# A change to a kernel

A Trainium2 kernel in Tile for eight cores. Each change is traced through the code before it is run; then its result is given, and at the end why.

## The inputs

From the reference program:

~~~python
kernel_name = 'mk_cond_resid_d1_seqx_r2_7e819d'
_drawn_inputs = setup_float32
def setup_float32(seed: int=0):
    np.random.seed(seed)
    _w = jnp.asarray
    def _rec_inputs():
        import jax
        import jax.numpy as jnp
        _rk = jax.random.key(0)
        x = -0.000125 + 0.9999 * jax.random.normal(jax.random.fold_in(_rk, 1), (8, 512, 512), jnp.float32)
        _lenS = 512 - jax.random.randint(jax.random.fold_in(_rk, 7), (8,), 0, max(1, 512 // 4) + 1, jnp.int32)
        _lenS2 = 512 - jax.random.randint(jax.random.fold_in(_rk, 8), (8,), 0, max(1, 512 // 4) + 1, jnp.int32)
        cond_1024 = -0.00493535 + 1.00056 * jax.random.normal(jax.random.fold_in(_rk, 11), (8, 512), jnp.float32)
        return (x, cond_1024)
    x, cond_1024 = _rec_inputs()
    def _L0_cond_setup():
        import jax, jax.numpy as jnp
        import numpy as np
        import math
        N, T, D, H = (64, 256, 512, 512)
        def lstm_forward(x, h0, Wx, Wh, b):
            Hd = h0.shape[1]
            xW = jnp.einsum('ntd,dg->ntg', x, Wx) + b
            c0 = jnp.zeros_like(h0)
            def step(carry, xw_t):
                prev_h, prev_c = carry
                a = xw_t + prev_h @ Wh
                i = jax.nn.sigmoid(a[:, :Hd])
                f = jax.nn.sigmoid(a[:, Hd:2 * Hd])
                o = jax.nn.sigmoid(a[:, 2 * Hd:3 * Hd])
                g = jnp.tanh(a[:, 3 * Hd:])
                next_c = f * prev_c + i * g
                next_h = o * jnp.tanh(next_c)
                return ((next_h, next_c), next_h)
            (_, _), hs = jax.lax.scan(step, (h0, c0), jnp.swapaxes(xW, 0, 1))
            return jnp.swapaxes(hs, 0, 1)
        key = jax.random.key(0)
        k1, k2, k3, k4 = jax.random.split(key, 4)
        x = jax.random.normal(k1, (N, T, D), dtype=jnp.float32)
        h0 = jax.random.normal(k2, (N, H), dtype=jnp.float32)
        Wx = jax.random.normal(k3, (D, 4 * H), dtype=jnp.float32) / math.sqrt(D)
        Wh = jax.random.normal(k4, (H, 4 * H), dtype=jnp.float32) / math.sqrt(H)
        b = jnp.zeros((4 * H,), dtype=jnp.float32)
        return {'x': x, 'h0': h0, 'Wx': Wx, 'Wh': Wh, 'b': b}
    _L0_cond_all = _L0_cond_setup()
    _L0_cond_in = {k: v for k, v in _L0_cond_all.items() if k in ('Wx', 'Wh', 'b')}
    del _L0_cond_all
    return {'x': x, 'cond_1024': cond_1024, 'L0_cond_Wx': _L0_cond_in['Wx'], 'L0_cond_Wh': _L0_cond_in['Wh'], 'L0_cond_b': _L0_cond_in['b']}
def setup_float32(seed=0):
    import zlib
    import numpy as np
    out = dict(_drawn_inputs(seed))
    spreads = {'L0_cond_b': (0.0, 0.1)}
    factors = {}
    for name, (base, spread) in spreads.items():
        noise = np.random.default_rng([zlib.crc32(name.encode()), seed]).standard_normal(out[name].shape)
        drawn = base * np.exp(spread * noise) if base else spread * noise
        out[name] = jnp.asarray(drawn.astype(out[name].dtype))
    for name, factor in factors.items():
        out[name] = (out[name] * factor).astype(out[name].dtype)
    return out
def setup_inputs():
    return {k: jnp.asarray(v).astype(jnp.bfloat16) for k, v in setup_float32(0).items()}
~~~

## The kernel

This version passes the check below.

~~~python
import concourse.bass as bass
import concourse.tile as tile
from concourse import mybir, replica_groups as rg
BF = mybir.dt.bfloat16
F32 = mybir.dt.float32
I32 = mybir.dt.int32
AF = mybir.ActivationFunctionType
OP = mybir.AluOpType
AX = mybir.AxisListType
ET = mybir.EngineType
N, T, D, H = 8, 512, 512, 512
W = 14
L = 10
S = 50
K = W + L
PB = 4
SH = 7
NJ = 52
Q = (0, 1, 3, 2)
PH = (8, 9, 0, 1, 2, 3, 6, 7, 4, 5)
GROUPS = tuple((k,) for k in range(W, K))
THR = 2.0 ** -6
assert K - 1 + L * (S - 1) >= T
def input_shard_spec():
    return {"x": (("core_a", "core_b", "hbm"), None, None)}
def sequential(tc, ins, x, out):
    nc = tc.nc
    cond, Wx, Wh, b = (ins[k] for k in ("cond_1024", "L0_cond_Wx", "L0_cond_Wh", "L0_cond_b"))
    with (
        tc.sbuf_pool(name="sq", bufs=1) as const,
        tc.sbuf_pool(name="sqw", bufs=2) as work,
        tc.psum_pool(name="sqp", bufs=1) as psp,
    ):
        wx = const.tile([128, 4, 2048], BF, name="swx")
        wh = const.tile([128, 4, 2048], BF, name="swh")
        nc.sync.dma_start(out=wx[:], in_=Wx[:, :].rearrange("(k p) c -> p k c", p=128))
        nc.scalar.dma_start(out=wh[:], in_=Wh[:, :].rearrange("(k p) c -> p k c", p=128))
        brow = const.tile([16, 128], BF, name="sbrow")
        nc.sync.dma_start(out=brow[:], in_=b[:].rearrange("(t p) -> t p", p=128))
        crow = const.tile([N, 512], BF, name="scrow")
        nc.scalar.dma_start(out=crow[:], in_=cond[:, :])
        ident = const.tile([128, 128], BF, name="sid")
        nc.gpsimd.memset(ident[:], 0.0)
        nc.gpsimd.affine_select(out=ident[:], in_=ident[:], compare_op=OP.not_equal, fill=1.0,
                                base=0, pattern=[[-1, 128]], channel_multiplier=1)
        pb = psp.tile([128, 16], F32, name="spb")
        nc.tensor.matmul(pb[:], brow[:], ident[0:16, 0:16], start=True, stop=True)
        bT = const.tile([128, 16], F32, name="sbT")
        nc.vector.tensor_copy(bT[:], pb[:])
        def transposed(dst, src):
            pt = psp.tile([128, 4, N], F32, name="spt")
            for k in range(4):
                nc.tensor.matmul(pt[:, k, :], src[:, k * 128 : k * 128 + 128], ident[0:N, 0:N], start=True, stop=True)
            nc.vector.tensor_copy(dst[:], pt[:])
        h = const.tile([128, 4, N], BF, name="sh")
        c = const.tile([128, 4, N], F32, name="sc")
        transposed(h, crow)
        nc.vector.memset(c[:], 0.0)
        with tc.For_i(0, T, 1) as t:
            xr = work.tile([N, D], BF, name="sxr")
            nc.sync.dma_start(out=xr[:], in_=x[:, bass.ds(t, 1), :].rearrange("n t d -> (n t) d"))
            xT = work.tile([128, 4, N], BF, name="sxT")
            transposed(xT, xr)
            ps = psp.tile([128, 16, N], F32, name="sps")
            for u in range(16):
                for k in range(4):
                    nc.tensor.matmul(ps[:, u, :], wx[:, k, u * 128 : u * 128 + 128], xT[:, k, :],
                                     start=(k == 0), stop=False)
                for k in range(4):
                    nc.tensor.matmul(ps[:, u, :], wh[:, k, u * 128 : u * 128 + 128], h[:, k, :],
                                     start=False, stop=(k == 3))
            ga = work.tile([128, 16, N], F32, name="sga")
            nc.vector.tensor_tensor(ga[:], ps[:], bT[:].unsqueeze(2).to_broadcast([128, 16, N]), OP.add)
            gs = work.tile([128, 16, N], F32, name="sgs")
            nc.scalar.activation(gs[:, 0:12], ga[:, 0:12], AF.Sigmoid)
            nc.scalar.activation(gs[:, 12:16], ga[:, 12:16], AF.Tanh)
            nc.vector.tensor_tensor(c[:], gs[:, 4:8], c[:], OP.mult)
            ig = work.tile([128, 4, N], F32, name="sig")
            nc.vector.tensor_tensor(ig[:], gs[:, 0:4], gs[:, 12:16], OP.mult)
            nc.vector.tensor_tensor(c[:], c[:], ig[:], OP.add)
            th = work.tile([128, 4, N], F32, name="sth")
            nc.scalar.activation(th[:], c[:], AF.Tanh)
            nc.vector.tensor_tensor(h[:], gs[:, 8:12], th[:], OP.mult)
            py = psp.tile([N, 4, 128], F32, name="spy")
            for k in range(4):
                nc.tensor.matmul(py[:, k, :], h[:, k, :], ident[:], start=True, stop=True)
            yo = work.tile([N, D], BF, name="syo")
            nc.vector.tensor_tensor(yo[:], py[:].rearrange("p k d -> p (k d)"), xr[:], OP.add)
            nc.scalar.dma_start(out=out[:, bass.ds(t, 1), :].rearrange("n t d -> (n t) d"), in_=yo[:])
def kernel(tc, ins, outs):
    nc = tc.nc
    out = outs[0]
    with (
        tc.sbuf_pool(name="const", bufs=1) as const,
        tc.sbuf_pool(name="work", bufs=3) as work,
        tc.psum_pool(name="pg", bufs=1) as pg,
        tc.psum_pool(name="pp", bufs=4) as pp,
    ):
        with tc.manual_schedule():
            cnt, xall = segments(tc, ins, out, const, work, pg, pp)
        flag = nc.values_load(cnt[:], min_val=0, max_val=1024, skip_runtime_bounds_check_because="a count of 1024 entries")
    with tc.If(flag > 0):
        sequential(tc, ins, xall, out)
def segments(tc, ins, out, const, work, pg, pp):
    nc = tc.nc
    x, cond, Wx, Wh, b = (ins[k] for k in ("x", "cond_1024", "L0_cond_Wx", "L0_cond_Wh", "L0_cond_b"))
    wx = [const.tile([128, 4, 512], BF, name=f"wx{q}") for q in range(4)]
    wh = [const.tile([128, 4, 512], BF, name=f"wh{k}") for k in range(4)]
    xs = const.tile([NJ, L, D], BF, name="xs")
    xT = const.tile([128, L, 4, NJ], BF, name="xT")
    xw1 = const.tile([128, 16, PB, NJ], BF, name="xw1")
    xw2 = [const.tile([128, 16, NJ], BF, name=f"xw2{f}") for f in range(PB, SH)]
    xws = const.tile([128, 16, L - SH, NJ], BF, name="xws")
    wz = const.tile([128, 256], BF, name="wz")
    ident = const.tile([128, 128], BF, name="ident")
    brow = const.tile([16, 128], BF, name="brow")
    crow = const.tile([1, 512], BF, name="crow")
    bT = const.tile([128, 16], F32, name="bT")
    tmp = const.tile([1, 1], F32, name="tmp")
    def psum():
        return pp.tile([128, 512], F32, name="pre")
    def nrow(f):
        return (T - 1 - f) // L + 1
    def wxv(q):
        return Wx[:, Q[q] * 512 : Q[q] * 512 + 512].rearrange("(k p) c -> p k c", p=128)
    def whv(k):
        return Wh[k * 128 : k * 128 + 128, :].rearrange("p (q c) -> p q c", q=4)
    nc.vector.memset(wz[:], 0.0)
    nc.vector.memset(tmp[:], 0.0)
    xo = x[:, :, :].rearrange("o t d -> (o t) d")
    nc.sync.dma_start(out=xs[0:48], in_=xo[0 : 48 * L, :].rearrange("(j f) d -> j f d", f=L))
    nc.sync.dma_start(out=xs[48:51], in_=xo[48 * L : 51 * L, :].rearrange("(j f) d -> j f d", f=L))
    nc.sync.dma_start(out=xs[51:52, 0 : T - 51 * L, :], in_=xo[51 * L : T, :].rearrange("(o f) d -> o f d", o=1))
    nc.scalar.activation(tmp[:], tmp[:], AF.Sigmoid)
    nc.sync.dma_start(out=wx[0][:, :, 0:256], in_=wxv(0)[:, :, 0:256])
    nc.scalar.dma_start(out=brow[:], in_=b[:].rearrange("(t p) -> t p", p=128))
    apid = nc.scalar.partition_id()
    nc.scalar.dma_start(out=crow[:], in_=cond[bass.ds(apid, 1), :])
    nc.sync.dma_start(out=wx[0][:, :, 256:512], in_=wxv(0)[:, :, 256:512])
    for q in (2, 1, 3):
        nc.sync.dma_start(out=wx[q][:], in_=wxv(q))
    for k in range(4):
        nc.sync.dma_start(out=wh[k][:], in_=whv(k))
    pid = nc.sync.partition_id()
    xloc = nc.dram_tensor("xloc", [T, D], BF)
    xall = nc.dram_tensor("xall", [N, T, D], BF)
    nc.gpsimd.memset(ident[:], 0.0)
    nc.gpsimd.affine_select(out=ident[:], in_=ident[:], compare_op=OP.not_equal, fill=1.0, base=0,
                            pattern=[[-1, 128]], channel_multiplier=1)
    nc.gpsimd.memset(xT[:, PH.index(2) : PH.index(2) + PB - 2, :, NJ - 1 : NJ], 0.0)
    nc.gpsimd.memset(xws[:, :, :, 0:1], 0.0)
    snap_h = const.tile([128, 4, S], BF, name="snap_h")
    snap_c = const.tile([128, 4, S], F32, name="snap_c")
    nseg = {k: min(S, (T - k) // L + 1) for g in GROUPS for k in g}
    widths = [(len(g) - 1) * S + nseg[g[-1]] + (W - 1 if i == 0 else 0) for i, g in enumerate(GROUPS)]
    E0 = len(GROUPS[0]) * S
    xg = [const.tile([w, 512], BF, name=f"xg{i}") for i, w in enumerate(widths[:-2])]
    hist = [const.tile([128, 4, len(g) * S + (W - 1 if i == 0 else 0)], BF, name=f"hist{i}") for i, g in enumerate(GROUPS)]
    ysb = [const.tile([w, 512], BF, name=f"y{i}") for i, w in enumerate(widths)]
    every = [const.tile([w, 8, 512], BF, name=f"every{i}") for i, w in enumerate(widths)]
    for i, g in enumerate(GROUPS[:-2]):
        for par, k in enumerate(g):
            nc.sync.dma_start(out=xg[i][par * S : par * S + nseg[k]],
                              in_=xo[k - 1 : k - 1 + L * (nseg[k] - 1) + 1 : L, :])
        if i == 0:
            nc.sync.dma_start(out=xg[0][E0 : widths[0]], in_=xo[0 : W - 1, :])
    nc.sync.dma_start(out=xloc[:, :], in_=xo)
    flg = const.tile([128, 1], F32, name="flg")
    flgs = const.tile([128, 8], F32, name="flgs")
    dif = const.tile([128, 2, 4, S - 1], F32, name="dif")
    ind = const.tile([128, 8], BF, name="ind")
    ones = const.tile([128, 1], BF, name="ones")
    cntf = const.tile([1, 1], F32, name="cntf")
    cnt = const.tile([1, 1], I32, name="cnt")
    nc.gpsimd.memset(ones[:], 1.0)
    def transposes(fs, eng):
        n, p, r = len(fs), PH.index(fs[0]), min(nrow(f) for f in fs)
        ps = psum()[:, 0 : n * 4 * r].rearrange("p (f k c) -> p f k c", f=n, k=4)
        for i, f in enumerate(fs):
            for k in range(4):
                nc.tensor.matmul(ps[:, i, k], xs[0:r, f, k * 128 : k * 128 + 128], ident[0:r, 0:r], start=True, stop=True)
        eng(xT[:, p : p + n, :, 0:r], ps)
    def vcopy(dst, src):
        nc.vector.tensor_copy(dst, src)
    def acopy(dst, src):
        nc.scalar.copy(dst, src)
    def unit(fs, q):
        n, p, r = len(fs), PH.index(fs[0]), nrow(fs[0])
        ps = psum()[:, 0 : n * 4 * r].rearrange("p (m f c) -> p m f c", m=4, f=n)
        for m in range(4):
            for k in range(4):
                nc.tensor.matmul(ps[:, m], wx[q][:, k, m * 128 : m * 128 + 128], xT[:, p : p + n, k, 0:r],
                                 start=(k == 0), stop=(k == 3))
        return fs, q, ps
    def unit_ev(fs, q, ps):
        for i, f in enumerate(fs):
            r = nrow(f)
            dst = xws[:, q * 4 : q * 4 + 4, f - SH, 1 : 1 + r] if f >= SH else xw2[f - PB][:, q * 4 : q * 4 + 4, 0:r]
            bias = bT[:, q * 4 : q * 4 + 4].unsqueeze(2).to_broadcast([128, 4, r])
            if q == 2:
                nc.vector.scalar_tensor_tensor(dst, ps[:, :, i], 2.0, bias, OP.mult, OP.add)
            else:
                nc.vector.tensor_tensor(dst, ps[:, :, i], bias, OP.add)
    def bulk(q, m):
        u, p, r = q * 4 + m, PH.index(0), NJ
        ps = psum()[:, 0 : PB * r].rearrange("p (f c) -> p f c", f=PB)
        for k in range(4):
            nc.tensor.matmul(ps, wx[q][:, k, m * 128 : m * 128 + 128], xT[:, p : p + PB, k, :],
                             start=(k == 0), stop=(k == 3))
        dst = xw1[:, u, :, 0:r]
        if m % 2:
            nc.scalar.activation(dst, ps, AF.Identity, bias=bT[:, u : u + 1], scale=2.0 if q == 2 else 1.0)
        elif q == 2:
            nc.vector.tensor_scalar(dst, ps, 2.0, bT[:, u : u + 1], OP.mult, OP.add)
        else:
            nc.vector.tensor_scalar(dst, ps, bT[:, u : u + 1], None, OP.add)
    warm = psum()
    for _ in range(15):
        nc.tensor.matmul(warm[:, 0:256], wz[:, 0:128], wz[:], start=True, stop=True)
    transposes([8, 9], acopy)
    transposes([0, 1], vcopy)
    transposes([2, 3], acopy)
    pb = psum()
    nc.tensor.matmul(pb[:, 0:16], brow[:], ident[0:16, 0:16], start=True, stop=True)
    nc.vector.tensor_copy(bT[:, 0:8], pb[:, 0:8])
    nc.vector.tensor_scalar(bT[:, 8:12], pb[:, 12:16], 2.0, None, OP.mult)
    nc.vector.tensor_copy(bT[:, 12:16], pb[:, 8:12])
    transposes([6, 7], vcopy)
    sa = [const.tile([128, 4, S], F32, name=f"sa{q}") for q in range(4)]
    sb = [const.tile([128, 4, 2, S], F32, name=f"sb{q}") for q in range(4)]
    c0 = const.tile([128, 4, S], F32, name="c0")
    h0 = const.tile([128, 4, S], BF, name="h0")
    def early_a(q, f):
        nc.scalar.activation(sa[q][:], xws[:, q * 4 : q * 4 + 4, f - SH, 0:S], AF.Sigmoid)
    def early_b(q):
        nc.scalar.activation(sb[q][:], xws[:, q * 4 : q * 4 + 4, 1:3, 0:S], AF.Sigmoid)
    def scale(k):
        nc.vector.tensor_scalar(wh[k][:, 3], wh[k][:, 3], 2.0, None, OP.mult)
    unit_ev(*unit((8, 9), 0))
    for m in range(4):
        bulk(0, m)
    early_b(0)
    unit_ev(*unit((8, 9), 2))
    unit_ev(*unit((7,), 0))
    unit_ev(*unit((7,), 2))
    early_b(2)
    early_a(0, 7)
    early_a(2, 7)
    bulk(2, 0)
    nc.vector.scalar_tensor_tensor(sb[0][:], sb[2][:], -0.5, sb[0][:], OP.add, OP.mult)
    nc.vector.scalar_tensor_tensor(sa[0][:], sa[2][:], -0.5, sa[0][:], OP.add, OP.mult)
    bulk(2, 1)
    unit_ev(*unit((8, 9), 1))
    early_b(1)
    nc.gpsimd.tensor_tensor(c0[:], sb[1][:, :, 0], sa[0][:], OP.mult)
    nc.gpsimd.tensor_tensor(sa[1][:], c0[:], sb[0][:, :, 0], OP.add)
    nc.gpsimd.tensor_tensor(sa[2][:], sb[1][:, :, 1], sa[1][:], OP.mult)
    nc.gpsimd.tensor_tensor(c0[:], sa[2][:], sb[0][:, :, 1], OP.add)
    for m in range(2, 4):
        bulk(2, m)
    unit_ev(*unit((9,), 3))
    early_a(3, 9)
    for m in range(4):
        bulk(1, m)
    pc = psum()
    for k in range(4):
        nc.tensor.matmul(pc[:, k : k + 1], crow[:, k * 128 : k * 128 + 128], ident[0:1, 0:1], start=True, stop=True)
    nc.scalar.activation(sb[3][:, :, 0], c0[:], AF.Tanh, scale=2.0)
    nc.vector.tensor_copy(h0[:, :, 0:1], pc[:, 0:4].unsqueeze(2))
    scale(0)
    scale(1)
    nc.vector.tensor_tensor(h0[:, :, 1:S], sa[3][:, :, 1:S], sb[3][:, :, 0, 1:S], OP.mult)
    nc.gpsimd.memset(c0[:, :, 0:1], 0.0)
    transposes([4, 5], acopy)
    bulk(3, 0)
    scale(2)
    for m in range(1, 4):
        bulk(3, m)
    scale(3)
    gates = [pg.tile([128, 4, S], F32, name=f"ps{m}") for m in range(4)]
    def xw_add(k, ms=range(4)):
        a, f = divmod(k - 1, L)
        c0 = a + (1 if f >= SH else 0)
        src = xw1[:, :, f] if f < PB else (xw2[f - PB][:] if f < SH else xws[:, :, f - SH])
        src = src.rearrange("p (q m) c -> p q m c", q=4)
        for m in ms:
            nc.tensor.matmul(gates[m][:], ident, src[:, :, m, c0 : c0 + S], start=True, stop=False,
                             skip_group_check=True)
    BLOCKS = ((0, 0), (1, 0), (2, 0), (3, 0), (0, 1), (1, 1), (2, 1), (0, 2), (0, 3), (1, 2), (1, 3), (2, 2), (2, 3),
              (3, 1), (3, 2), (3, 3))
    FIRST = ((0, 0), (1, 0), (0, 1), (1, 1), (2, 0), (2, 1), (3, 0), (0, 2), (0, 3), (1, 2), (1, 3), (2, 2), (2, 3),
             (3, 1), (3, 2), (3, 3))
    def wh_blocks(k, hp):
        for m, kk in BLOCKS if k > 1 else FIRST:
            if k == 1 and kk == 0 and m > 1:
                xw_add(1, (m,))
            for q in range(4):
                nc.tensor.matmul(gates[m][:, q, :], wh[kk][:, Q[q], m * 128 : m * 128 + 128], hp[:, kk, :],
                                 start=False, stop=(kk == 3), skip_group_check=True)
    state = {"h": h0, "c": c0}
    def cell(k, other_work, tail_work=lambda half: None):
        cp = state["c"]
        if k == W - 1:
            ht, ct = snap_h, snap_c
        else:
            ct = work.tile([128, 4, S], F32, name="c")
            if k < W:
                ht = work.tile([128, 4, S], BF, name="h")
            else:
                i = [k in g for g in GROUPS].index(True)
                par = GROUPS[i].index(k)
                ht = hist[i][:, :, par * S : par * S + S]
        gs = [work.tile([128, 4, S], F32, name=f"gs{m}") for m in range(4)]
        th = [work.tile([128, S], F32, name=f"th{m}") for m in range(4)]
        ig = [work.tile([128, S], F32, name=f"ig{m}") for m in range(4)]
        fc = [work.tile([128, S], F32, name=f"fc{m}") for m in range(4)]
        def a_gates(m, lo, hi):
            nc.scalar.activation(gs[m][:, lo:hi], gates[m][:, lo:hi], AF.Sigmoid)
        def a_th(m):
            nc.scalar.activation(th[m][:], ct[:, m], AF.Tanh, scale=2.0)
        def v_ig(m):
            nc.vector.scalar_tensor_tensor(ig[m][:], gs[m][:, 2], -0.5, gs[m][:, 0], OP.add, OP.mult)
        def v_add(m):
            nc.vector.tensor_tensor(ct[:, m], fc[m][:], ig[m][:], OP.add)
        def v_h(m):
            nc.vector.tensor_tensor(ht[:, m], gs[m][:, 3], th[m][:], OP.mult)
        a_gates(0, 0, 3)
        a_gates(1, 0, 4)
        a_gates(2, 0, 4)
        a_gates(0, 3, 4)
        a_gates(3, 0, 3)
        for m in range(4):
            nc.gpsimd.tensor_tensor(fc[m][:], gs[m][:, 1], cp[:, m], OP.mult)
        for fn, m in ((v_ig, 0), (v_ig, 1), (v_add, 0), (v_ig, 2), (v_add, 1), (v_ig, 3)):
            fn(m)
        other_work()
        a_th(0)
        a_gates(3, 3, 4)
        for fn, m in ((a_th, 1), (v_h, 0), (v_add, 2)):
            fn(m)
        tail_work(0)
        for fn, m in ((a_th, 2), (v_add, 3), (a_th, 3), (v_h, 1), (v_h, 2), (v_h, 3)):
            fn(m)
        tail_work(1)
        state["h"], state["c"] = ht, ct
    def y_x(i, lo, hi):
        aa, ff = divmod(GROUPS[i][0] - 1, L)
        yp = psum()
        nc.tensor.matmul(yp[0 : widths[i], lo:hi], ident[0 : widths[i] + aa, aa : aa + widths[i]],
                         xs[0 : widths[i] + aa, ff, lo:hi], start=True, stop=False, skip_group_check=True)
        return yp
    def y_h(i, yp, start, chunks=range(4)):
        for kk in chunks:
            nc.tensor.matmul(yp[0 : widths[i], kk * 128 : kk * 128 + 128], hist[i][:, kk, 0 : widths[i]], ident,
                             start=start, stop=start or kk == chunks[-1], skip_group_check=True)
    def y_store(i, first=0):
        for par, kk in enumerate(GROUPS[i]):
            n = nseg[kk]
            for lo, hi in ((0, 48), (48, n)):
                nc.sync.dma_start(
                    out=out[first:N, kk - 1 + L * lo : kk - 1 + L * (hi - 1) + 1 : L, :].rearrange("n j d -> j n d"),
                    in_=every[i][par * S + lo : par * S + hi, first:N])
        if i == 0:
            nc.sync.dma_start(out=out[:, 0 : W - 1, :].rearrange("n j d -> j n d"),
                              in_=every[i][E0 : widths[i]])
    def y_store_own(i):
        k, n = GROUPS[i][0], nseg[GROUPS[i][0]]
        nc.sync.dma_start(out=out[0:1, k - 1 : k - 1 + L * (n - 1) + 1 : L, :].rearrange("o j d -> (o j) d"),
                          in_=ysb[i][0:n])
    with tc.collective(replica_groups=[list(range(8))], shared_outs=[flgs[:], xall[:, :, :]] + [e[:] for e in every],
                       sems=len(GROUPS) + 4) as cc:
        def y_send(i):
            return cc.remote_dma_broadcast_einops(every[i][:], ysb[i][:], remote_sem=cc.sems[i],
                                                  repeat="R p f -> S p R f")
        def y_send_first(i, more=lambda: None):
            for arm in tc.SwitchCoreId([ET.Pool], n=128):
                lead = arm.logical - arm.logical % 8
                to = [rg.logical_to_physical_core_id(lead + r, arm.node_id_4) for r in range(8)]
                pa = rg.CoreAddress.from_physical(to[0])
                masks = [rg.get_dma_mask_from_physical(p, to[0]) for p in to]
                if arm.logical > lead:
                    r, mask = arm.logical - lead, masks[arm.logical - lead]
                    parts = 16 // mask.bit_count()
                    cuts = [widths[i] // 2 * p for p in range(parts)] + [widths[i]]
                    for lo, hi in zip(cuts, cuts[1:]):
                        cc.remote_dma(every[i][lo:hi, r, :], ysb[i][lo:hi, :], remote_sem=cc.sems[i],
                                      pid=pa.pnc, routing_id=pa.rid, dma_engine_mask=mask, local_sem=cc.sems[i + 4])
                    cc.wait_inc(cc.sems[i + 4], 16, acquire_for_writing=[ysb[i][:]])
                more()
                if arm.logical == lead:
                    cc.wait_inc(cc.sems[i], 7 * 16, acquire=[every[i][:]])
        def y_recv(i, inc):
            cc.wait_inc(cc.sems[i], inc, acquire=[every[i][:]])
            y_store(i)
        xw_add(1, range(2))
        late = [((f,), q) for f in range(PB, SH) for q in range(4)] + [((7,), 1), ((7,), 3), ((8,), 3)]
        last = {g[-1]: i for i, g in enumerate(GROUPS)}
        pend, incs = {}, {}
        for k in range(1, K):
            hp = state["h"]
            wh_blocks(k, hp)
            def other_work():
                if 2 <= k <= W:
                    e0 = E0 + k - 2
                    nc.gpsimd.tensor_copy(hist[0][:, :, e0 : e0 + 1], hp[:, :, 0:1])
            ev = [unit(*late.pop(0)) for _ in range(3 if k < 3 else 2) if late]
            i = last.get(k - 1)
            if i is not None:
                pend[i] = psum() if k < K - 1 else y_x(i, 0, 512)
                y_h(i, pend[i], k < K - 1)
            if k == K - 1:
                ytail = [y_x(i + 1, lo, lo + 256) for lo in (0, 256)]
            def tail_work(half):
                lo = 256 * half
                nc.scalar.copy(ysb[i][:, lo : lo + 256], pend[i][0 : widths[i], lo : lo + 256])
            if k == K - 1:
                cell(k, other_work, tail_work)
            else:
                cell(k, other_work)
                xw_add(k + 1)
            for e in ev:
                unit_ev(*e)
            if i is not None:
                if k < K - 1:
                    nc.vector.tensor_tensor(ysb[i][:], pend[i][0 : widths[i]], xg[i][:], OP.add)
                if k < K - 1:
                    incs[i] = y_send(i)
                else:
                    y_send_first(i)
            if k == 4:
                incx = cc.remote_dma_broadcast_einops(xall[:, :, :].flatten(), xloc[:, :].flatten(),
                                                      remote_sem=cc.sems[len(GROUPS) + 1], repeat="R c -> S (R c)")
            i = last.get(k - 2)
            if i is not None and k < K - 1:
                y_recv(i, incs[i])
        fh, fcs = state["h"], state["c"]
        nc.gpsimd.tensor_tensor(dif[:, 1], fcs[:, :, 0 : S - 1], snap_c[:, :, 1:S], OP.subtract)
        i = len(widths) - 1
        for lo, eng in ((0, nc.scalar.copy), (2, nc.vector.tensor_copy)):
            yp = ytail[lo // 2]
            y_h(i, yp, False, range(lo, lo + 2))
            ev = eng(ysb[i][:, lo * 128 : lo * 128 + 256], yp[0 : widths[i], lo * 128 : lo * 128 + 256])
        nc.vector.tensor_tensor(dif[:, 0], fh[:, :, 0 : S - 1], snap_h[:, :, 1:S], OP.subtract)
        nc.vector.tensor_reduce(flg[:], dif[:].rearrange("p a b c -> p (a b c)"), AX.X, OP.max,
                                apply_absolute_value=True)
        def flag_send():
            incs["f"] = cc.remote_dma_broadcast_einops(flgs[:], flg[:], remote_sem=cc.sems[len(GROUPS)], repeat="R p f -> S p (R f)")
        y_send_first(i, flag_send)
        cc.wait_inc(cc.sems[len(GROUPS) + 1], incx, acquire=[xall[:, :, :]])
        cc.wait_inc(cc.sems[i - 2], incs[i - 2], acquire=[every[i - 2][:]])
        with tc.If(pid == 0):
            y_store(i - 2)
            y_store_own(i - 1)
            y_store(i - 1, 1)
            y_store_own(i)
            y_store(i, 1)
        cc.wait_inc(cc.sems[len(GROUPS)], incs["f"], acquire=[flgs[:]])
    nc.vector.tensor_scalar(ind[:], flgs[:], THR, None, OP.is_gt)
    pf = psum()
    nc.tensor.matmul(pf[0:1, 0:8], ones[:], ind[:], start=True, stop=True)
    nc.vector.tensor_reduce(cntf[:], pf[0:1, 0:8], AX.X, OP.add)
    nc.vector.tensor_copy(cnt[:], cntf[:])
    return cnt, xall
~~~

## The check

Each version is built for the chip and then run in the instruction-level simulator with its race detector on. The run must end, and the outputs must be finite and agree with the reference within bounds. A version can fail by a data race, a semaphore race, a deadlock, NaN or inf, wrong values, a read of memory that it has not written, or a refusal by the build. The simulator fills memory that was never written with NaN and refuses most reads of bytes that still belong to an earlier tile. Tile gives a tile its slot at its first write; tiles of one tag take their slots in the order in which the code first writes them, while other ready work may be reordered; a deadlock over slots is found when the kernel is built. The race detector takes semaphore waits and drains, with what follows from them, as order. Queue order serves between TensorE's matmuls and transposes, except in the row-tile case below; on another engine it does not order a compute instruction's write after an earlier compute instruction's read, whatever the distance. It also counts as data races, when nothing orders them, two engines on one PSUM bank and 32-partition quadrant, reads included; two matmuls from different row tiles of one tiling mode into one bank and quadrant; and two Pool instructions in which different Q7 cores both read or both write the same 16 partitions, the cores being counted from each operand's start partition. A wait on an engine's compute instruction covers its earlier compute instructions. Most reads of SBUF or PSUM bytes last written under another tensor's name are refused, padding included.

## Change 1, to the kernel above

~~~diff
--- before.py
+++ after.py
@@ -298,7 +298,7 @@
                 nc.tensor.matmul(gates[m][:, q, :], wh[kk][:, Q[q], m * 128 : m * 128 + 128], hp[:, kk, :],
                                  start=False, stop=(kk == 3), skip_group_check=True)
     state = {"h": h0, "c": c0}
-    def cell(k, other_work, tail_work=lambda half: None):
+    def cell(k, other_work, tail_work=lambda: None):
         cp = state["c"]
         if k == W - 1:
             ht, ct = snap_h, snap_c
@@ -338,10 +338,9 @@
         a_gates(3, 3, 4)
         for fn, m in ((a_th, 1), (v_h, 0), (v_add, 2)):
             fn(m)
-        tail_work(0)
+        tail_work()
         for fn, m in ((a_th, 2), (v_add, 3), (a_th, 3), (v_h, 1), (v_h, 2), (v_h, 3)):
             fn(m)
-        tail_work(1)
         state["h"], state["c"] = ht, ct
     def y_x(i, lo, hi):
         aa, ff = divmod(GROUPS[i][0] - 1, L)
@@ -385,7 +384,6 @@
                     for lo, hi in zip(cuts, cuts[1:]):
                         cc.remote_dma(every[i][lo:hi, r, :], ysb[i][lo:hi, :], remote_sem=cc.sems[i],
                                       pid=pa.pnc, routing_id=pa.rid, dma_engine_mask=mask, local_sem=cc.sems[i + 4])
-                    cc.wait_inc(cc.sems[i + 4], 16, acquire_for_writing=[ysb[i][:]])
                 more()
                 if arm.logical == lead:
                     cc.wait_inc(cc.sems[i], 7 * 16, acquire=[every[i][:]])
@@ -406,18 +404,20 @@
             ev = [unit(*late.pop(0)) for _ in range(3 if k < 3 else 2) if late]
             i = last.get(k - 1)
             if i is not None:
-                pend[i] = psum() if k < K - 1 else y_x(i, 0, 512)
+                if k < K - 1:
+                    pend[i] = psum()
                 y_h(i, pend[i], k < K - 1)
             if k == K - 1:
                 ytail = [y_x(i + 1, lo, lo + 256) for lo in (0, 256)]
-            def tail_work(half):
-                lo = 256 * half
-                nc.scalar.copy(ysb[i][:, lo : lo + 256], pend[i][0 : widths[i], lo : lo + 256])
+            def tail_work():
+                nc.scalar.copy(ysb[i][:], pend[i][0 : widths[i], 0:512])
             if k == K - 1:
                 cell(k, other_work, tail_work)
             else:
                 cell(k, other_work)
                 xw_add(k + 1)
+            if k == K - 2:
+                pend[i + 1] = y_x(i + 1, 0, 512)
             for e in ev:
                 unit_ev(*e)
             if i is not None:
~~~

### Trace

1. The hunks in order.
 - `cell` takes a `tail_work` without an argument.
 - `cell` calls it once, after `v_add(2)`, and the second call after the last `v_h` goes.
 - `y_send_first` loses `cc.wait_inc(cc.sems[i + 4], 16, acquire_for_writing=[ysb[i][:]])`. This touches sems 12 and 13 and tiles `ysb[8]` and `ysb[9]`.
 - `pend[i]` is made with `psum()` only for k < K-1.
 - `tail_work` becomes one copy of 512 columns from PSUM to `ysb[i]`.
 - At k == K-2, `pend[i + 1] = y_x(i + 1, 0, 512)` is issued after `xw_add(k + 1)`. This touches tag `pre` with 4 slots, plus `ident` and `xs`.

2. Are the calls consistent? For k < 23, `cell(k, other_work)` uses the default `lambda: None`, and `tail_work()` passes nothing. At k = 23 the closure takes no argument either. No call with `half` remains. The signatures agree.

3. Does `pend[8]` exist before k = 23 reads it? GROUPS is (14,) to (23,), so `last[14]` = 0 and `last[23]` = 9. At k = 15, `i` = 0 and `pend[0] = psum()`. At k = 18, `i` = 3. At k = 22, `last.get(21)` = 7, so `pend[7]` is made by `psum()` and `pend[8]` by `y_x(8, 0, 512)`. At k = 23, `last.get(22)` = 8, and `y_h(8, pend[8], False)` finds it. At k = 22 nothing rebinds `i` between its assignment and the new line. The later `i = last.get(k - 2)` comes after it and is recomputed in the next trip. The key is present.

4. Shapes in the moved call. For i = 8, `divmod(21, 10)` gives aa = 2, ff = 1. `nseg[22]` = min(50, 490 // 10 + 1) = 50, so the width is 50. The operands are `ident[0:52, 2:52]` and `xs[0:52, 1, 0:512]`. Row 51 of `xs` is loaded for f < 512 - 510 = 2, so f = 1 is written. The output is 50 partitions by 512 fp32, exactly one 2 KiB bank. No unwritten byte is read.

5. Accumulation bits. `y_x` uses start=True over the bank, and the four matmuls of `y_h` use start=False on disjoint 128-column chunks. Could another start=True reach that bank in between? The `wh_blocks(23)` matmuls go to the `gates` banks. `xw_add(23)` is issued before `y_x` and also goes to `gates`. Live tiles do not share a bank. The partial sum survives across the iteration, since the TensorE matmuls land in order and the next additions find the bits set.

6. Slots of tag `pre`. The `late` list has 12 + 3 = 15 units: 3 each at k = 1 and 2, then 2 each, so it is empty by k = 7. From k = 15 the tag serves only the outputs: pend[0] at k = 15, up to pend[7] at k = 22, then pend[8] at the end of k = 22, two `ytail` tiles at k = 23, and `pf` at the end. pend[8] takes the slot of pend[4], whose reader is the vector add at k = 19. The two ytail tiles take the slots of pend[5] and pend[6], whose adds were at k = 20 and 21. `pf` takes the slot of pend[7].

7. Does moving the allocation make a cycle? At k = 22, `y_x(8)` stands before the vector add of pend[7] in code order. It needs pend[4]'s slot, not pend[7]'s, so it does not wait on that add. The order of first writes, pend[7], pend[8], ytail0, ytail1, is the same as before. There is no deadlock here, and no two tiles of the tag are live in one bank.

8. The merged copy. `nc.scalar.copy(ysb[i][:], pend[i][0 : widths[i], 0:512])` reads 50 partitions of one bank and writes all of `ysb[8]`, [50, 512] bf16 in SBUF. This is legal for ScalarE. Both halves were formerly copied, and both are still covered. Its writers are the `y_x` matmul of k = 22 and the four `y_h` matmuls on chunks 0 to 3, all issued before `cell(23)`. Is TensorE writing that bank while ScalarE reads it? `ytail` is in two other banks, and the gates are elsewhere. The send of `ysb[8]` follows the copy, and Tile supplies that dependency. In the ScalarE queue the copy sits between `a_th(1)` and `a_th(2)`, and it needs nothing from them, so no circular wait forms.

9. The removed wait. On each core with `arm.logical > lead`, the transfers name `local_sem=cc.sems[i + 4]`. With `parts = 16 // mask.bit_count()`, the parts together give the 16 that the old line consumed. For i = 8 that is sem 12, and for i = 9 it is sem 13. `sems=len(GROUPS) + 4` = 14, so the indices are in range, and sems 10 and 11 belong to the flags and `xall`. Is there any other wait on 12 or 13? The remaining waits are on `cc.sems[i]` with i up to 9, `cc.sems[len(GROUPS)]` and `cc.sems[len(GROUPS) + 1]`. None touches 12 or 13.

10. Is `ysb[8]` or `ysb[9]` rewritten afterwards inside `segments`? `ysb[8]` is written only by `tail_work`, and `ysb[9]` only by the two copies before its send. `y_store_own` reads them. So no data race arises inside this block. After it, the `const` pool closes and `sequential` may take those bytes, with no local completion before it. That code runs only under `tc.If(flag > 0)`. With a contracting recurrence and threshold 2^-6, the flag count is expected to be 0, so this hazard is probably not executed.

11. Could another wait cover the local increments? A non-lead core has no `7 * 16` wait, because `if arm.logical == lead` guards it. The arrival at the lead is never reported back. The flag broadcast is queued after the second send on Pool, but two DMAs through the same engine are not ordered, as the Trainium skill's page on DMA bandwidth and descriptors says; the full completion increment shows that one has finished. The waits on `xall`, `every[7]` and the flags concern other transfers. Hence, on seven cores, 16 increments to sem 12 and 16 to sem 13 are ordered with nothing that follows.

12. What follows for those semaphores? The collective ends and the kernel's tail comes, where semaphores are released or cleared. An increment arriving at a clear that nothing orders behind it is a semaphore race. A drain of Pool does not show that the SDMA engines have finished these sends. The code that ends the collective is not printed, so whether it drains or clears these semaphores cannot be settled from these lines. The broadcasts pass no `local_sem`, so they do not show how an explicit one is treated when it is left unwaited.

13. Weighing. The early `y_x` and the merged copy close on slot order, shapes and bits. The one real loss is the only wait for semaphores 12 and 13 and for the reads of `ysb[8]` and `ysb[9]`. No overwrite of those tiles is executed when the flag is 0, so a data race is less likely than a complaint about the increments against the final clear. The forecast is a semaphore race, with a fair chance of passing if the end of the collective covers these increments or leaves them alone.

Verdict before the run: it fails with a semaphore race (chance of passing: 38 in 100).

### Result

The version failed with a semaphore race.

~~~text
concourse.bass_interp.WorkerRaceCondition: Worker process crashed during simulation: 2 (exit code 1), 4 (exit code 1), 5 (exit code 1), 6 (exit code 1), 7 (exit code 1), 8 (exit code 1)
Worker 2 raised bass_rust.SemaphoreRace: Pool (I-7636) clears semaphore 113:collective_12_88 from 16 to 0 but is not ordered after these increments of it, which may then land after it:
Pool (I-3481) (incremented it to 16)
(The other workers' errors are in this exception's `raised`, and on stderr.)
~~~

## Trying a fix

Steps 9, 11 and 12 found it. On worker 2, Pool I-3481 raises semaphore 113 (collective_12_88, likely `cc.sems[12]`) to 16, and Pool I-7636 clears it unordered. The repair must announce that 16 again for both sends, so the deleted `cc.wait_inc` line returns in its arm.

~~~diff
--- before.py
+++ after.py
@@ -384,5 +384,6 @@
                     for lo, hi in zip(cuts, cuts[1:]):
                         cc.remote_dma(every[i][lo:hi, r, :], ysb[i][lo:hi, :], remote_sem=cc.sems[i],
-                                      pid=pa.pnc, routing_id=pa.rid, dma_engine_mask=mask, local_sem=cc.sems[i + 4])
+                                       pid=pa.pnc, routing_id=pa.rid, dma_engine_mask=mask, local_sem=cc.sems[i + 4])
+                    cc.wait_inc(cc.sems[i + 4], 16, acquire_for_writing=[ysb[i][:]])
                 more()
                 if arm.logical == lead:
~~~

The restored line announces 16 on semaphores 12 and 13, and every announced count is waited for at the kernel's end, before the clear. It also guards later writes to the sources. The declaration holds no engine, so it adds no cycle. The early `y_x` keeps the four `pre` slots in the same order, and the single copy covers both halves. The remaining risk is a second fault in these two, hidden by the first message. Chance of passing: 93 in 100.

The patched version passed the check.

The run confirms that the one restored line is enough for the check, with the early `y_x` and the single copy of 512 columns kept; the patched version was not run on a chip. It cures the fault by giving the clears their missing order, and takes back only the deleted wait. No run tested the early `y_x` or the merged copy alone, so neither is proven separately. The one line serves both sends.

## Why change 1 failed

The deciding rule is in the message: a clear must be ordered after every earlier increment of its semaphore. That the end of a Tile kernel, on a collective's semaphores such as `cc.sems`, waits only for announced counts is a settled fact about the tools. Before the change, the deleted line announced the 16 for both sends, though it executes nothing by itself.

On a chip no harm is shown by the code or the message, where the count already stood at 16 at the clear; only the checker objects (not run).

The trace in hindsight. The forecast was right, and for the right cause. Steps 9, 11 and 12 decided it, and they hold.

Step 12 rested on unprinted code for the end of the collective and left the clear open. The message settles that the clear exists and is unordered. Step 13's "fair chance of passing" hung on that same doubt.

The hazard of step 10, `sequential` reusing the bytes of `ysb`, was not reported. In the patched version the restored line covers later writes of `ysb[i]`. The early `y_x` and the merged copy of steps 3 to 8 stand unchanged in the patched version, which supports closing them.

To carry over. When a `cc.wait_inc` is removed, check whether a transfer still names that semaphore as `local_sem` or `remote_sem`. Even if no buffer is rewritten, the clear at the end must be ordered after its increments. An announced count gives that order, because the kernel's end waits for it; without it, something else must order them.
